# A change to a kernel

A Trainium2 kernel in raw Bass. Each change is traced through the code before it is run; then its result is given, and at the end why.

## The inputs

From the reference program:

~~~python
kernel_name = 'mk_decoder_preln_d1_seqx_r4_f0cea7'
~~~

The reference program's inputs, by name, type and shape:

~~~text
x: float32 [4, 1024, 256]
ctx_768: float32 [4, 77, 192]
L0_attn_W_in: float32 [1088, 256]
L0_attn_dw_weight: float32 [512, 4]
L0_attn_dw_bias: float32 [512]
L0_attn_W_bc: float32 [4096, 512]
L0_attn_W_out: float32 [256, 512]
L0_attn_skip: float32 [512]
L0_attn_A_log: float32 [32, 32]
L0_attn_dt_bias: float32 [32]
L0_xattn_wq: float32 [256, 256]
L0_xattn_bq: float32 [256]
L0_xattn_wk: float32 [192, 256]
L0_xattn_bk: float32 [256]
L0_xattn_wv: float32 [192, 256]
L0_xattn_bv: float32 [256]
L0_xattn_wo: float32 [256, 256]
L0_xattn_bo: float32 [256]
L0_ffn_sW1: float32 [1, 256, 1024]
L0_ffn_sb1: float32 [1, 1024]
L0_ffn_sW2: float32 [1, 1024, 256]
L0_ffn_sb2: float32 [1, 256]
L0_ffn_rW1: float32 [15, 256, 512]
L0_ffn_rb1: float32 [15, 512]
L0_ffn_rW2: float32 [15, 512, 256]
L0_ffn_rb2: float32 [15, 256]
L0_ffn_gW: float32 [256, 15]
L0_ffn_gb: float32 [15]
~~~

## The kernel

This version passes the check below. Parts that the changes do not touch are left out, as marked.

~~~python
from contextlib import ExitStack
import numpy as np
import concourse.bass as bass
from concourse import mybir
F32 = mybir.dt.float32
I32 = mybir.dt.int32
ALU = mybir.AluOpType
ACT = mybir.ActivationFunctionType
AX = mybir.AxisListType
P = 128
B, T, DM = 4, 1024, 256
NTOK = B * T
DI, H, N, DH = 512, 32, 32, 16
KCONV = 4
L = 64
CH = 4
UT = CH * L
NU = NTOK // UT
TT = UT // P
NT = NTOK // P
UPB = T // UT
G, J = 8, 4
LANES = G * CH
EPS_LN, EPS_BC = 1e-5, 1e-8
DT_MIN, DT_MAX, Y_MAX = 1e-4, 0.1, 0.106
class Signal:
    def __init__(self, sem, per):
        self.sem, self.per = sem, per
    def wait(self, eng, u, k):
        eng.wait_ge(self.sem, k if u is None else u * self.per + k)
def constants():
    c = {}
    c["ident"] = np.eye(P, dtype=np.float32)
    jn = np.arange(P) // N
    hn = jn[:, None] * G + np.arange(G)[None]
    c["sel"] = (hn[:, :, None] == np.arange(H)[None, None]).astype(np.float32)
    c["causal"] = (np.arange(L)[None] >= (np.arange(P) % L)[:, None]).astype(np.float32)
    r = np.ones((P, UT), np.float32)
    r[:, ::L] = 0
    c["resetm"] = r
    par = (np.arange(P) // 16) % 2
    c["parity"] = np.stack([par == 0, par == 1], 1).astype(np.float32)
    c["pick"] = np.tile(((np.arange(P) % 32)[:, None, None] == np.arange(4)[None, :, None]).astype(np.float32),
                        (1, 1, SK))
    c["onesz"] = np.tile((np.arange(32)[None] // DQ == np.arange(2)[:, None]).astype(np.float32)[None], (SK, 1, 1))
    c["allones"] = np.ones((P, P), np.float32)
    c["before"] = (np.arange(P)[:, None] < np.arange(P)[None]).astype(np.float32)
    c["thr"] = np.tile(np.arange(NTOK // RT, dtype=np.float32)[None] * RT, (P, 1))
    c["tids"] = np.arange(NRT + 2, dtype=np.float32)[None]
    c["padid"] = (NTOK + (np.arange(P)[:, None] * ZR + np.arange(ZR)[None]) % RT).astype(np.int32)
    c["tokid"] = (np.arange(NT)[None] * P + np.arange(P)[:, None]).astype(np.int32)
    return c
PT = 512
NPASS = NTOK // PT
PA = PT // P
PBANKS = 5
PAD = (KCONV - 1) * B
assert PA == B
def projection_order():
    order = [("xT", 0, k) for k in range(2)]
    for u in range(NPASS):
        order += [("val", u, m) for m in range(4)] + [("par", u, 0)]
        if u > 0:
            order += [("vt", u - 1, b) for b in range(B)]
        if u + 1 < NPASS:
            order += [("xT", u + 1, k) for k in range(2)]
        order += [("gate", u, m) for m in range(4)]
    return order + [("vt", NPASS - 1, b) for b in range(B)]
PRING = projection_order()
PIDX = {k: i for i, k in enumerate(PRING)}
def projections(nc, d, x, st, wbc):
    with ExitStack() as ctx:
        def sb(name, shape, dt=F32):
            return ctx.enter_context(nc.sbuf_tensor("p_" + name, shape, dt))
        def ps(name, shape):
            return ctx.enter_context(nc.psum_tensor("pp_" + name, shape, F32))
        def sem(name):
            return ctx.enter_context(nc.semaphore("p_" + name))
        ident = sb("ident", [P, P])
        win = sb("win", [P, 2, 2 * DI + 2 * H])
        convw = sb("convw", [P, 4, KCONV])
        convb = sb("convb", [P, 4])
        epsln = sb("epsln", [P, 1])
        xt = sb("xt", [P, NPASS, PA, DM])
        bst = sb("bst", [P, NPASS, PA, 6])
        mv = sb("mv", [P, NPASS, PA, 2])
        std = sb("std", [P, NPASS, PA])
        rstd = sb("rstd", [P, NPASS, PA])
        xn = sb("xn", [P, 2, PA, DM])
        xnt = sb("xnt", [P, 2, 2, PT])
        vraw = sb("vraw", [P, 2, 4, PT + PAD])
        cv = sb("cv", [P, 4, PT])
        valt = sb("valt", [P, 2, 4, PT])
        vtok = sb("vtok", [P, 2, B, 2, DI])
        sg = sb("sg", [P, 2, 4, PT])
        rawp = sb("rawp", [2 * H, PT])
        ring = ps("ring", [P, PBANKS, 512])
        w_loaded = sem("w_loaded")
        NW = 4
        init_ready = sem("init_ready")
        x_first = sem("x_first")
        x_in = sem("x_in")
        wbc_in = sem("wbc_in")
# ... lines 104 to 131 left out
            def store_raw(u):
                sp.wait_ge(raw_ready, u + 1)
                for q in range(2):
                    sp.dma_start(st["raw"][q, u // 2, :, (u % 2) * PT:(u % 2 + 1) * PT],
                                 rawp[q * H:(q + 1) * H, :]).then_inc(raw_out, 16)
            def store_sg(u):
                sp.wait_ge(sg_ready, 4 * u + 4)
                for v in range(2):
                    sp.dma_start(st["sg"][2 * u + v], sg[:, u % 2, :, v * UT:(v + 1) * UT]).then_inc(sg_out[u % 2], 16)
            def store_valt(u):
                sp.wait_ge(valt_ready, 4 * u + 4)
                for v in range(2):
                    sp.dma_start(st["valt"][2 * u + v], valt[:, u % 2, :, v * UT:(v + 1) * UT]) \
                        .then_inc(valt_out[u % 2], 16)
            def store_vtok(u):
                sp.wait_ge(vtok_ready, 2 * B * (u + 1))
                for v in range(2):
                    for q in range(2):
                        sp.dma_start(st["vtok"][2 * u + v, q], vtok[v * L:(v + 1) * L, u % 2, :, q, :]) \
                            .then_inc(vtok_out[u % 2], 16)
# ... lines 152 to 182 left out
            def normed_turned(u):
                pe.wait_ge(xn_ready, u + 1)
                for k in range(2):
                    o = put(("xT", u, k))
                    for a in range(PA):
                        mm = pe.transpose(o[:, a * P:(a + 1) * P], xn[:, u % 2, a, k * P:(k + 1) * P], ident[:])
                    mm.then_inc(ring_full, 1)
# ... lines 190 to 202 left out
            def gates(u):
                for m in range(4):
                    o = put(("gate", u, m))
                    for k in range(2):
                        mm = pe.matmul(o, win[:, k, m * P:(m + 1) * P], xnt[:, u % 2, k, :],
                                       start=(k == 0), stop=(k == 1))
                    mm.then_inc(ring_full, 1)
            def values_turned(u):
                pe.wait_ge(valt_ready, 4 * u + 4)
                for b in range(B):
                    o = put(("vt", u, b))
                    for k in range(4):
                        mm = pe.transpose(o[:, k * P:(k + 1) * P],
                                          valt[:, u % 2, k, :].rearrange("p (t b) -> p t b", b=B)[:, :, b], ident[:])
                    mm.then_inc(ring_full, 1)
# ... lines 218 to 227 left out
        def _(act):
            act.wait_ge(init_ready, 1)
            act.wait_ge(stats_ready, 1)
            nc.scalar.activation(std[:, 0], mv[:, 0, :, 1], ACT.Sqrt, bias=epsln[:, 0:1]).then_inc(std_ready, 1)
            def take(key):
                n = PIDX[key]
                act.wait_ge(ring_full, n + 1)
                return ring[:, n % PBANKS, :]
            def normed_turned(u):
                for k in range(2):
                    o = take(("xT", u, k))
                    nc.scalar.copy(xnt[:, u % 2, k, :].rearrange("p (t b) -> p b t", b=B),
                                   o.rearrange("p (b t) -> p b t", b=B)).then_inc(xnt_ready, 1)
# ... lines 241 to 250 left out
            def gates(u):
                if u >= 2:
                    act.wait_ge(sg_out[u % 2], 32 * (u // 2))
                for m in range(4):
                    o = take(("gate", u, m))
                    nc.scalar.activation(sg[:, u % 2, m, :], o, ACT.Silu).then_inc(sg_ready, 1)
            def convolved(u):
                if u >= 2:
                    act.wait_ge(valt_out[u % 2], 32 * (u // 2))
                for m in range(4):
                    act.wait_ge(conv_ready, 4 * u + m + 1)
                    nc.scalar.activation(valt[:, u % 2, m, :], cv[:, m, :], ACT.Silu).then_inc(valt_ready, 1)
            def values_turned(u):
                if u >= 2:
                    act.wait_ge(vtok_out[u % 2], 64 * (u // 2))
                for b in range(B):
                    o = take(("vt", u, b)).rearrange("p (x q e) -> p x q e", q=2, e=DH)
                    for q in range(2):
                        nc.scalar.copy(vtok[:, u % 2, b, q, :].rearrange("p (x q e) -> p x q e", q=2, e=DH)[:, :, q, :],
                                       o[:, :, q, :]).then_inc(vtok_ready, 1)
            normed_turned(0)
            for u in range(NPASS):
                values(u)
                if u == 0:
                    act.wait_ge(stats_ready, 2)
                    nc.scalar.activation(std[:, 1:].rearrange("p u a -> p (u a)"),
                                         mv[:, 1:, :, 1].rearrange("p u a -> p (u a)"), ACT.Sqrt,
                                         bias=epsln[:, 0:1]).then_inc(std_ready, 1)
                else:
                    values_turned(u - 1)
                if u + 1 < NPASS:
                    normed_turned(u + 1)
                gates(u)
                convolved(u)
            values_turned(NPASS - 1)
        @block.vector
        def _(dve):
            V = nc.vector
            V.memset(epsln[:], EPS_LN)
            V.memset(vtok[:], 0.0)
            V.memset(vraw[:, 1, :, PT:], 0.0).then_inc(init_ready, 1)
            dve.wait_ge(init_ready, 1)
            chain = [0]
            def link(ins):
                chain[0] += 1
                ins.then_inc(step, 1)
                dve.wait_ge(step, chain[0])
            def statistics(u0, u1, k):
                for u in range(u0, u1):
                    for a in range(PA):
                        ins = V.bn_stats(bst[:, u, a, :], xt[:, u, a, :])
                link(ins)
                for u in range(u0, u1):
                    for a in range(PA):
                        ins = V.bn_aggr(mv[:, u, a, :], bst[:, u, a, :])
                ins.then_inc(stats_ready, 1)
                dve.wait_ge(std_ready, k)
                link(V.reciprocal(rstd[:, u0:u1], std[:, u0:u1]))
            def normed(u):
                if u >= 2:
                    dve.wait_ge(xnt_ready, 2 * (u - 1))
                for a in range(PA):
                    ins = V.tensor_scalar(xn[:, u % 2, a, :], xt[:, u, a, :], mv[:, u, a, 0:1], rstd[:, u, a:a + 1],
                                          ALU.subtract, ALU.mult)
                ins.then_inc(xn_ready, 1)
            def convolution(u):
                for k in range(4):
                    dve.wait_ge(vraw_ready, 4 * u + k + 1)
                    if u > 0:
                        dve.wait_ge(valt_ready, 4 * (u - 1) + k + 1)
                    link(V.tensor_copy(vraw[:, u % 2, k, 0:PAD], vraw[:, 1 - u % 2, k, PT:PT + PAD]))
                    link(V.tensor_scalar(cv[:, k, :], vraw[:, u % 2, k, PAD:], convw[:, k, 3:4], convb[:, k:k + 1],
                                         ALU.mult, ALU.add))
                    for q in range(3):
                        ins = V.scalar_tensor_tensor(cv[:, k, :], vraw[:, u % 2, k, q * B:q * B + PT],
                                                     convw[:, k, q:q + 1], cv[:, k, :], ALU.mult, ALU.add)
                        if q == 2:
                            ins.then_inc(conv_ready, 1)
                        else:
                            link(ins)
            dve.wait_ge(x_first, 16)
            statistics(0, 1, 1)
            normed(0)
            dve.wait_ge(x_in, 16 * (NPASS - 1))
            statistics(1, NPASS, 2)
            dve.wait_ge(w_loaded, 16 * NW)
            for u in range(NPASS):
                if u + 1 < NPASS:
                    normed(u + 1)
                convolution(u)
GP = G // 2
UQ = NU // B
def mixer(nc, d, st, wbc, x, x1):
    with ExitStack() as ctx:
        def sb(name, shape, dt=F32):
            return ctx.enter_context(nc.sbuf_tensor(name, shape, dt))
        def ps(name, shape):
            return ctx.enter_context(nc.psum_tensor(name, shape, F32))
        def sem(name):
            return ctx.enter_context(nc.semaphore(name))
        ident = sb("ident", [P, P])
        sel = sb("sel", [P, G, H])
        causal = sb("causal", [P, L])
        resetm = sb("resetm", [P, UT])
        wout = sb("wout", [P, 4, DM])
        amat = sb("amat", [P, G])
        nega = sb("nega", [P, G])
        skip = sb("skip", [P, 4])
        one = sb("one", [P, 1])
        epsb = sb("epsb", [P, 1])
        phi = sb("phi", [P, L + 1, 2, 2, LANES])
        dtb = sb("dtb", [P, 1])
        coef = sb("coef", [P, 2, G, UT])
        uu = sb("uu", [P, 2, 2, LANES])
        pinv = sb("pinv", [P, G, UT])
        iqe = sb("iqe", [P, LANES])
        pend = sb("pend", [P, 2, LANES])
        em = sb("em", [P, 2, 2, LANES])
        valt = sb("valt", [P, 2, 4, UT])
        dub = sb("dub", [P, B, DI])
        sg = sb("sg", [P, 4, UT])
        xs = sb("xs", [P, 2, DM])
        bc = sb("bc", [P, GP, 4, 2, UT])
        sq = sb("sq", [P, 2, 2, UT])
        nr = sb("nr", [P, UT])
        pq = sb("pq", [P, 2, UT])
        fb = sb("fb", [P, 2, 2, UT])
        fc = sb("fc", [P, 2, 2, UT])
        m1 = sb("m1", [P, 2, UT])
        m2 = sb("m2", [P, 2, UT])
        km = sb("km", [P, J, UT])
        btt = sb("btt", [P, 2, B, P])
        hc = sb("hc", [P, GP, 2, 2, B, DH])
        hpad = sb("hpad", [P, 2, 2, B, 2 * DH])
        ring = ps("ring", [P, 2, 512])
        ssp = ps("ssp", [P, 512])
        kp = ps("kp", [P, J, 512])
        yp = ps("yp", [P, 512])
        raw_in = sem("raw_in")
        raw_ready = sem("raw_ready")
        dt_ready = sem("dt_ready")
        par_ready = sem("par_ready")
        par_first = sem("par_first")
        par_out = sem("par_out")
        w_loaded = sem("w_loaded")
        NW = 7
        set_ready = sem("set_ready")
        w_in = sem("w_in")
        r_in = sem("r_in")
        pq_in = sem("pq_in")
        iqe_in = sem("iqe_in")
        valt_in = sem("valt_in")
        dub_in = sem("dub_in")
        sg_in = sem("sg_in")
        x_in = sem("x_in")
        x_out = sem("x_out")
        fac_out = sem("fac_out")
        fb_in = sem("fb_in")
        fc_in = sem("fc_in")
        ring_full = sem("ring_full")
        bc_ready = sem("bc_ready")
        sq_ready = sem("sq_ready")
        sums_done = sem("sums_done")
        nr_root = sem("nr_root")
        nr_log = sem("nr_log")
        nr_ready = sem("nr_ready")
        fac_ready = sem("fac_ready")
        coef_ready = sem("coef_ready")
        evolved = sem("evolved")
        ln_ready = sem("ln_ready")
        cum_ready = sem("cum_ready")
        pinv_ready = sem("pinv_ready")
        in_ready = sem("in_ready")
        out_ready = sem("out_ready")
        bt_full = sem("bt_full")
        btt_ready = sem("btt_ready")
        k_full = sem("k_full")
        km_ready = sem("km_ready")
        y_full = sem("y_full")
        post_ready = sem("post_ready")
        hpad_ready = sem("hpad_ready")
        o_full = sem("o_full")
        x1_ready = sem("x1_ready")
        step = sem("dve_step")
        def turns(v):
            return v.rearrange("p (t b) -> p t b", b=B)
        xv = x.rearrange("(b u q t) m -> u b t q m", b=B, q=2, t=L // 2)
        x1v = x1.rearrange("(b u q t) m -> u b t q m", b=B, q=2, t=L // 2)
        def par(u, q):
            return st["par"][u % UQ, q, H * (u // UQ):H * (u // UQ) + H]
        space = phi[:].rearrange("p t i k l -> p (t i k l)")
        ey, th, yv, qa, qi, qp, dt = (space[:, T * i:T * (i + 1)] for i in range(7))
        ones = space[:, 7 * T:7 * T + L]
        rows_of = (yv, dt, th, qa, ey)
        block = ctx.enter_context(nc.Block())
        @block.sync
        def _(sp):
            def heads(v, j):
                return v.rearrange("(j g) t -> j g t", j=J)[j].unsqueeze(0).broadcast_to([N, G, v.shape[-1]])
            def load_coefs(u, i):
                for j in range(J):
                    sp.dma_start(coef[N * j:N * j + N, i], heads(par(u, 3 * i), j)).then_inc(w_in, 16)
            def load_ratio(u):
                for j in range(J):
                    sp.dma_start(pinv[N * j:N * j + N], heads(par(u, 4), j)).then_inc(r_in, 16)
            def load_small(u):
                for q in range(3):
                    sp.dma_start(pq[H * q:H * q + H, u % 2, :], par(u, q)).then_inc(pq_in, 16)
                for j in range(J):
                    sp.dma_start(iqe[N * j:N * j + N, :].rearrange("p (g b) -> p g b", b=B),
                                 heads(par(u, 2)[:, UT - B:UT], j)).then_inc(iqe_in, 16)
            def load_valt(u):
                sp.dma_start(valt[:, u % 2], st["valt"][u]).then_inc(valt_in, 16)
            def load_dub(u):
                sp.dma_start(dub[:], st["vtok"][u].rearrange("q s b m -> (q s) b m")).then_inc(dub_in, 16)
            def load_sg(u):
                sp.dma_start(sg[:], st["sg"][u]).then_inc(sg_in, 16)
            def load_x(u):
                for b in range(B):
                    sp.dma_start(xs[b::B], xv[u, b]).then_inc(x_in, 16)
            def store_x(u):
                sp.wait_ge(x1_ready, u + 1)
                for b in range(B):
                    sp.dma_start(x1v[u, b], xs[b::B]).then_inc(x_out, 16)
            def store_factors(n):
                sp.wait_ge(fac_ready, n + 1)
                sp.dma_start(st["fac"][n], nr[:]).then_inc(fac_out, 16)
            def load_factors(dst, signal, n, c0):
                gp = n % GP
                src = st["fac"][n].rearrange("(c j g i) t -> g j c (i t)", c=4, j=J, g=GP)[gp]
                for j in range(J):
                    sp.dma_start(dst[N * j:N * j + N].rearrange("p c i t -> p c (i t)"),
                                 src[j, c0:c0 + 2].unsqueeze(0).broadcast_to([N, 2, 2 * UT])).then_inc(signal, 16)
            def load_input_factors(n):
                if n > 0:
                    sp.wait_ge(in_ready, n)
                sp.wait_ge(fac_out, 16 * (n + 1))
                load_factors(fb, fb_in, n, 0)
            def load_output_factors(n):
                if n > 0:
                    sp.wait_ge(out_ready, n)
                load_factors(fc, fc_in, n, 2)
# ... lines 493 to 507 left out
            sp.wait_ge(par_first, 16 * 5)
            load_coefs(0, 0)
            load_coefs(0, 1)
            sp.wait_ge(par_ready, UQ)
            for q, src in enumerate(rows_of):
                sp.dma_start(st["par"][1:, q].rearrange("c p t -> p c t"),
                             src[:, UT:].rearrange("p (c t) -> p c t", c=UQ - 1)).then_inc(par_out, 16)
            load_ratio(0)
            sp.wait_ge(set_ready, 2)
            load_small(0)
            sp.wait_ge(par_out, 16 * 5)
            store_factors(0)
            load_input_factors(0)
            load_output_factors(0)
            store_factors(1)
            for u in range(NU):
                n0 = GP * u
                more = u + 1 < NU
                load_input_factors(n0 + 1)
                if u > 0:
                    sp.wait_ge(y_full, n0)
                    load_dub(u)
                load_output_factors(n0 + 1)
                if more:
                    if u > 0:
                        sp.wait_ge(post_ready, n0)
                    load_valt(u + 1)
                store_factors(n0 + 2)
                if more:
                    sp.wait_ge(evolved, u + 1)
                    load_coefs(u + 1, 0)
                load_input_factors(n0 + 2)
                if u > 0:
                    sp.wait_ge(o_full, u)
                    load_sg(u)
                load_output_factors(n0 + 2)
                if more:
                    load_small(u + 1)
                    load_coefs(u + 1, 1)
                if u > 0:
                    store_x(u - 1)
                store_factors(n0 + 3)
                load_input_factors(n0 + 3)
                load_output_factors(n0 + 3)
                if u > 0:
                    sp.wait_ge(x_out, 16 * B * u)
                    load_x(u)
                if more:
                    sp.wait_ge(out_ready, n0 + GP)
                    load_ratio(u + 1)
                    store_factors(n0 + 4)
                    load_input_factors(n0 + 4)
                    load_output_factors(n0 + 4)
                    store_factors(n0 + 5)
            store_x(NU - 1)
            sp.wait_ge(x_out, 16 * B * NU)
        @block.tensor
        def _(pe):
            pe.wait_ge(w_loaded, 16 * NW)
            pe.wait_ge(set_ready, 2)
            def projected(u, gp, i):
                n = GP * u + gp
                p = 4 * n + i
                g, first = 2 * gp + i // 2, 2 * (i % 2)
                if gp == 0 and i == 0:
                    pe.wait_ge(valt_in, 16 * (u + 1))
                if p >= 2:
                    pe.wait_ge(sq_ready, p - 1)
                for v in range(2):
                    for k in range(4):
                        mm = pe.matmul(ring[:, p % 2, v * UT:(v + 1) * UT], wbc[:, k, g, first + v, :], valt[:, u % 2, k, :],
                                       start=(k == 0), stop=(k == 3))
                mm.then_inc(ring_full, 1)
            def summed(u, gp, half):
                n = GP * u + gp
                g = 2 * gp + half
                pe.wait_ge(sq_ready, 4 * n + 2 * half + 2)
                if half == 0 and n > 0:
                    pe.wait_ge(nr_root, n)
                for i in range(2):
                    for v in range(2):
                        c = 2 * i + v
                        mm = pe.matmul(ssp[H * c:H * c + H, 0:UT], sel[:, g, :], sq[:, i, v, :],
                                       start=(half == 0), stop=(half == 1))
                mm.then_inc(sums_done, 1)
            def inputs_turned(u, gp):
                n = GP * u + gp
                pe.wait_ge(in_ready, n + 1)
                if n > 0:
                    pe.wait_ge(km_ready, n)
                for v in range(2):
                    for b in range(B):
                        mm = pe.transpose(kp[:, v, b * P:(b + 1) * P],
                                          turns(bc[:, gp, v].rearrange("p i t -> p (i t)"))[:, :, b], ident[:])
                    mm.then_inc(bt_full, 1)
            def causal_products(u, gp):
                n = GP * u + gp
                pe.wait_ge(out_ready, n + 1)
                pe.wait_ge(btt_ready, 2 * n + 2)
                for b in range(B):
                    for v in range(2):
                        for i in range(2):
                            for j in range(J):
                                r = slice(N * j, N * j + N)
                                mm = pe.matmul(kp[L * i:L * i + L, j, b * L:(b + 1) * L],
                                               turns(bc[r, gp, v, i, :])[:, :, b],
                                               turns(bc[r, gp, 2 + v, i, :])[:, :, b],
                                               start=(v == 0), stop=(v == 1), skip_group_check=True)
                mm.then_inc(k_full, 1)
            def mixed_states(u, gp, more, un, gn):
                n = GP * u + gp
                pe.wait_ge(hpad_ready, 2 * n + 2)
                if gp == 0:
                    pe.wait_ge(dub_in, 16 * (u + 1))
                    if u > 0:
                        pe.wait_ge(x1_ready, u)
                else:
                    pe.wait_ge(post_ready, n)
                for b in range(B):
                    for i in range(2):
                        for v in range(2):
                            for j in range(J):
                                r = slice(N * j, N * j + N)
                                pe.matmul(yp[r, b * L:(b + 1) * L], hpad[r, v, i, b, :],
                                          turns(bc[r, gp, 2 + v, i, :])[:, :, b],
                                          start=(b == 0 and i == 0 and v == 0), stop=False, skip_group_check=True)
                    if b == 0 and more:
                        summed(un, gn, 1)
                for v in range(2):
                    for b in range(B):
                        for j in range(J):
                            q0 = (gp * J + j) * 2 * DH
                            o = yp[N * j:N * j + N, UT + v * P:UT + (v + 1) * P]
                            pe.matmul(o.rearrange("p (i b e) -> p b i e", i=2, b=B)[:, b],
                                      btt[:, v, b, N * j:N * j + N], dub[:, b, q0:q0 + 2 * DH],
                                      start=False, stop=True, skip_group_check=True)
            def mixed_values(u, gp):
                n = GP * u + gp
                pe.wait_ge(km_ready, n + 1)
                for b in range(B):
                    for j in range(J):
                        q0 = (gp * J + j) * 2 * DH
                        mm = pe.matmul(yp[N * j:N * j + N, b * L:(b + 1) * L], dub[:, b, q0:q0 + 2 * DH],
                                       km[:, j, b * L:(b + 1) * L], start=False, stop=True, skip_group_check=True)
                mm.then_inc(y_full, 1)
            def outputs(u):
                pe.wait_ge(post_ready, GP * u + GP)
                for q in range(2):
                    for k in range(4):
                        mm = pe.matmul(yp[:, q * DM:(q + 1) * DM], sg[:, k, q * P:(q + 1) * P], wout[:, k, :],
                                       start=(k == 0), stop=(k == 3), skip_group_check=True)
                mm.then_inc(o_full, 1)
            for gp in range(GP - 1):
                for i in range(4):
                    projected(0, gp, i)
                    if i == 2:
                        summed(0, gp, 0)
                    elif i == 0 and gp > 0:
                        summed(0, gp - 1, 1)
            summed(0, GP - 2, 1)
            for u in range(NU):
                for gp in range(GP):
                    un, gn = (u, GP - 1) if gp == 0 else (u + 1, gp - 1)
                    more = un < NU
                    inputs_turned(u, gp)
                    if more:
                        projected(un, gn, 0)
                        projected(un, gn, 1)
                    if gp == 0 and u > 0:
                        outputs(u - 1)
                    causal_products(u, gp)
                    if more:
                        projected(un, gn, 2)
                        summed(un, gn, 0)
                        projected(un, gn, 3)
                    mixed_states(u, gp, more, un, gn)
                    mixed_values(u, gp)
            outputs(NU - 1)
        @block.scalar
        def _(act):
            act.wait_ge(raw_in, 48)
            nc.scalar.activation(ey, ey, ACT.Exp, bias=dtb[:, 0:1]).then_inc(raw_ready, 1)
            nc.scalar.activation(th, th, ACT.Tanh, scale=0.5).then_inc(raw_ready, 1)
            act.wait_ge(w_loaded, 16 * NW)
            act.wait_ge(set_ready, 2)
            nc.scalar.activation(amat[:], nega[:], ACT.Exp).then_inc(set_ready, 1)
            act.wait_ge(set_ready, 3)
            nc.scalar.mul(nega[:], amat[:], -1.0).then_inc(set_ready, 1)
            act.wait_ge(set_ready, 4)
            def coefs(u):
                act.wait_ge(w_in, 128 * (u + 1))
                for g in range(G):
                    ins = nc.scalar.activation(coef[:, 0, g, :], coef[:, 0, g, :], ACT.Copy, scale=nega[:, g:g + 1])
                ins.then_inc(coef_ready, 1)
            def decays(u):
                act.wait_ge(r_in, 64 * (u + 1))
                for g in range(G):
                    nc.scalar.activation(pinv[:, g, :], pinv[:, g, :], ACT.Ln, bias=one[:, 0:1],
                                         scale=amat[:, g:g + 1]).then_inc(ln_ready, 1)
            def decayed(u):
                act.wait_ge(cum_ready, u + 1)
                nc.scalar.activation(pinv[:], pinv[:], ACT.Exp, scale=-1.0).then_inc(pinv_ready, 1)
            def projected(u, gp, i):
                n = GP * u + gp
                p = 4 * n + i
                g, first = 2 * gp + i // 2, 2 * (i % 2)
                act.wait_ge(ring_full, p + 1)
                o = ring[:, p % 2, :].rearrange("p (v t) -> p v t", v=2)
                nc.scalar.copy(bc[:, gp, first:first + 2, i // 2, :], o).then_inc(bc_ready, 1)
                if p >= 2:
                    act.wait_ge(sums_done, p // 2)
                nc.scalar.activation(sq[:, p % 2], o, ACT.Square).then_inc(sq_ready, 1)
            def norms(u, gp):
                n = GP * u + gp
                act.wait_ge(sums_done, 2 * n + 2)
                if n > 0:
                    act.wait_ge(fac_out, 16 * n)
                nc.scalar.activation(nr[:], ssp[:, 0:UT], ACT.Sqrt).then_inc(nr_root, 1)
                act.wait_ge(nr_root, n + 1)
                nc.scalar.activation(nr[:], nr[:], ACT.Ln, bias=epsb[:, 0:1]).then_inc(nr_log, 1)
                act.wait_ge(nr_log, n + 1)
                nc.scalar.activation(nr[:], nr[:], ACT.Exp, scale=-1.0).then_inc(nr_ready, 1)
            def inputs_turned(u, gp):
                n = GP * u + gp
                if n > 0:
                    act.wait_ge(y_full, n)
                for v in range(2):
                    act.wait_ge(bt_full, 2 * n + v + 1)
                    nc.scalar.copy(btt[:, v], kp[:, v, :].rearrange("p (b m) -> p b m", b=B)).then_inc(btt_ready, 1)
            def states(u, gp):
                if u > 0:
                    act.wait_ge(post_ready, GP * (u - 1) + gp + 1)
                if GP * u + gp >= 1:
                    act.wait_ge(y_full, GP * u + gp)
                for i in range(2):
                    nc.scalar.copy(hpad[:, :, i, :, i * DH:(i + 1) * DH], hc[:, gp, :, i]).then_inc(hpad_ready, 1)
            for gp in range(GP - 1):
                for i in range(4):
                    projected(0, gp, i)
                    if gp > 0 and i == 0:
                        norms(0, gp - 1)
                    if gp == 1 and i == 2:
                        coefs(0)
                        decays(0)
            norms(0, GP - 2)
            decayed(0)
            for u in range(NU):
                for gp in range(GP):
                    un, gn = (u, GP - 1) if gp == 0 else (u + 1, gp - 1)
                    more = un < NU
                    inputs_turned(u, gp)
                    if more:
                        projected(un, gn, 0)
                        projected(un, gn, 1)
                    states(u, gp)
                    if u + 1 < NU:
                        if gp == 2:
                            decays(u + 1)
                        if gp == 3:
                            decayed(u + 1)
                    if more:
                        projected(un, gn, 2)
                        projected(un, gn, 3)
                        norms(un, gn)
                    if gp == 0 and u + 1 < NU:
                        coefs(u + 1)
        @block.vector
        def _(dve):
            V = nc.vector
            chain = [0]
            def mark(ins):
                chain[0] += 1
                ins.then_inc(step, 1)
                return chain[0]
            def need(k):
                dve.wait_ge(step, k)
            def link(ins):
                need(mark(ins))
            def rows(row, t0, g):
                return phi[:, t0:t0 + L, row, :, g * B:(g + 1) * B].rearrange("p t k b -> p k t b")
            def twice(v):
                return turns(v).unsqueeze(1).broadcast_to([P, 2, L, B])
            def split(v):
                return v.rearrange("p k (t b) -> p k t b", b=B)
            def spread(v):
                return v.unsqueeze(len(v.shape)).broadcast_to([*v.shape, DH])
            for i in range(2):
                V.memset(pq[:, i, :], 1.0)
            V.memset(hc[:], 0.0)
            V.memset(hpad[:], 0.0)
            V.memset(one[:], 1.0).then_inc(set_ready, 1)
            V.memset(epsb[:], EPS_BC).then_inc(set_ready, 1)
            def by_chunk(v):
                return v.rearrange("p (c t b) -> p c t b", c=UQ, b=B)
            V.memset(ones, 1.0)
            for c in range(UQ):
                ins = V.memset(by_chunk(qp)[:, c, 0, :], 1.0)
            link(ins)
            dve.wait_ge(raw_ready, 2)
            link(V.tensor_scalar(ey, ey, Y_MAX, None, ALU.min))
            link(V.tensor_scalar(yv, ey, 1.0 / 7, None, ALU.mult))
            for cst in (-1.0 / 6, 1.0 / 5, -1.0 / 4, 1.0 / 3, -1.0 / 2, 1.0):
                link(V.scalar_tensor_tensor(yv, yv, cst, ey, ALU.add, ALU.mult))
            V.tensor_scalar(dt, yv, DT_MIN, DT_MAX, ALU.max, ALU.min).then_inc(dt_ready, 1)
            dve.wait_ge(dt_ready, 1)
            link(V.tensor_scalar(th, th, 0.25, 0.25, ALU.mult, ALU.add))
            link(V.tensor_tensor(yv, dt, th, ALU.mult))
            link(V.tensor_scalar(qa, yv, 1.0, None, ALU.add))
            for c in range(UQ):
                for b in range(B):
                    ins = V.tensor_tensor_scan(by_chunk(qi)[:, c, :, b], by_chunk(qa)[:, c, :, b], ones, 1.0,
                                               ALU.mult, ALU.mult)
            link(ins)
            for c in range(UQ):
                ins = V.tensor_copy(by_chunk(qp)[:, c, 1:, :], by_chunk(qi)[:, c, 0:L - 1, :])
            link(ins)
            for c in range(UQ):
                s = slice(UT * c, UT * c + UT)
                V.tensor_tensor(yv[:, s], dt[:, s], qp[:, s], ALU.mult)
                link(V.reciprocal(th[:, s], qi[:, s]))
                link(V.tensor_tensor(qa[:, s], dt[:, s], th[:, s], ALU.mult))
                V.tensor_tensor(ey[:, s], yv[:, s], qa[:, s], ALU.mult).then_inc(par_ready, 1)
            dve.wait_ge(w_loaded, 16 * NW)
            dve.wait_ge(set_ready, 4)
            dve.wait_ge(par_ready, UQ)
            dve.wait_ge(par_first, 16 * 5)
            dve.wait_ge(par_out, 16 * 5)
            for i in range(2):
                for k in range(2):
                    ins = V.memset(phi[:, 0, i, k, :], 1.0 if i == k else 0.0)
            link(ins)
            last = [None, None]
            def evolve(u, t0, t1):
                if t0 == 0:
                    dve.wait_ge(coef_ready, u + 1)
                    if u > 0:
                        dve.wait_ge(out_ready, GP * u)
                for t in range(t0, t1):
                    made = [None, None]
                    for k in range(2):
                        if t > t0:
                            need(last[k])
                        made[k] = mark(V.tensor_tensor(
                            uu[:, k].rearrange("p i (g b) -> p i g b", b=B),
                            phi[:, t, ::-1, k, :].rearrange("p i (g b) -> p i g b", b=B),
                            coef[:, :, :, t * B:(t + 1) * B], ALU.mult))
                    for k in range(2):
                        need(made[k])
                        ins = V.tensor_tensor(phi[:, t + 1, :, k, :], phi[:, t, :, k, :], uu[:, k], ALU.add)
                        if t + 1 == L and k == 1:
                            ins.then_inc(evolved, 1)
                        else:
                            last[k] = mark(ins)
                need(chain[0])
            def accumulate(u):
                for h in range(2):
                    dve.wait_ge(ln_ready, G * u + B * h + B)
                    v = pinv[:, B * h:B * h + B, :].rearrange("p g (t b) -> p (g t) b", b=B)
                    for b in range(B):
                        ins = V.tensor_tensor_scan(v[:, :, b], resetm[:], v[:, :, b], 0.0, ALU.mult, ALU.add)
                ins.then_inc(cum_ready, 1)
            def factors(n):
                dve.wait_ge(nr_ready, n + 1)
                u = n // GP
                if n % GP == 0:
                    dve.wait_ge(pq_in, 48 * (u + 1))
                V.tensor_tensor(nr[:], nr[:], pq[:, u % 2, :], ALU.mult).then_inc(fac_ready, 1)
            def ends(u):
                dve.wait_ge(pinv_ready, u + 1)
                dve.wait_ge(iqe_in, 64 * (u + 1))
                link(V.tensor_copy(pend[:, 1, :].rearrange("p (g b) -> p g b", b=B), pinv[:, :, UT - B:UT]))
                link(V.tensor_tensor(pend[:, 0], pend[:, 1], iqe[:], ALU.mult))
                link(V.tensor_tensor(em[:], phi[:, L], pend[:].unsqueeze(2).broadcast_to([P, 2, 2, LANES]), ALU.mult))
# ... lines 881 to 953 left out
            def residual(u):
                dve.wait_ge(o_full, u + 1)
                dve.wait_ge(x_in, 16 * B * (u + 1))
                V.tensor_tensor(xs[:], yp[:].rearrange("p (q m) -> p q m", q=2), xs[:], ALU.add).then_inc(x1_ready, 1)
# ... lines 958 to 1004 left out
def attention(nc, d, x, x1):
    st = {k: nc.dram_tensor(k + "_scratch", shape, dt).ap() for k, shape, dt in (
        ("raw", (2, B, H, T), F32), ("sg", (NU, P, 4, UT), F32), ("vtok", (NU, 2, L, B, DI), F32),
        ("valt", (NU, P, 4, UT), F32), ("par", (UQ, 5, P, UT), F32), ("fac", (NU * GP, P, UT), F32))}
    with nc.sbuf_tensor("wbc", [P, 4, G, 4, P], F32) as wbc:
        projections(nc, d, x, st, wbc)
        mixer(nc, d, st, wbc, x, x1)
SK, DC = 77, 192
DQ = DM // 16
XU = 512
XNU = NTOK // XU
XA = XU // P
XF = 3
def cross_ring():
    tiles = [("kT", 0), ("kT", 1), ("v", 0), ("v", 1), ("xT", 0, 0), ("xT", 0, 1), ("q", 0, 0), ("q", 0, 1)]
    for u in range(XNU):
        if u + 1 < XNU:
            tiles += [("xT", u + 1, 0), ("xT", u + 1, 1), ("q", u + 1, 0), ("q", u + 1, 1)]
        tiles.append(("mT", u))
        if u > 0:
            tiles += [("out", u - 1, 0), ("out", u - 1, 1)]
    return tiles + [("out", XNU - 1, 0), ("out", XNU - 1, 1)]
XRING = cross_ring()
XIDX = {k: i for i, k in enumerate(XRING)}
def cross_attention(nc, d, x1, xres, mv2):
    with ExitStack() as ctx:
        def sb(name, shape):
            return ctx.enter_context(nc.sbuf_tensor("x_" + name, shape, F32))
        def ps(name, shape):
            return ctx.enter_context(nc.psum_tensor("xp_" + name, shape, F32))
        def sem(name):
            return ctx.enter_context(nc.semaphore("x_" + name))
# ... lines 1037 to 1073 left out
        NW = 16
# ... lines 1075 to 1124 left out
            def put(key):
                i = XIDX[key]
                if i >= 2:
                    taken, k = emptied[XRING[i - 2]]
                    pe.wait_ge(taken, k)
                return ring[:, i % 2, :]
            def normed_turned(u, k):
                pe.wait_ge(xn_ready, u + 1)
                o = put(("xT", u, k))
                for a in range(XA):
                    mm = pe.transpose(o[:, a * P:(a + 1) * P], xn[:, a, k * P:(k + 1) * P], ident[:])
                mm.then_inc(ring_full, 1)
            def queries(u, m):
                pe.wait_ge(xnt_ready, 2 * u + 2)
                o = put(("q", u, m))
                for k in range(2):
                    mm = pe.matmul(o, wq[:, k, m * P:(m + 1) * P], xnt[:, k, :], start=(k == 0), stop=(k == 1))
                mm.then_inc(ring_full, 1)
# ... lines 1143 to 1155 left out
            def largest_turned(u):
                pe.wait_ge(mx_ready, 4 * u + 4)
                o = put(("mT", u))
                for a in range(XA):
                    mm = pe.transpose(o[:, a * P:(a + 1) * P], mx[:, a].rearrange("p r e -> p (r e)"), ident[:])
                mm.then_inc(ring_full, 1)
# ... lines 1162 to 1241 left out
        def _(act):
            act.wait_ge(w_loaded, 16 * NW)
            act.wait_ge(set_ready, 5)
            def take(key):
                i = XIDX[key]
                act.wait_ge(ring_full, i + 1)
                return ring[:, i % 2, :]
            def roots(n0, n1, count):
                act.wait_ge(stat_ready, count)
                nc.scalar.activation(std[:, n0:n1], mv[:, n0:n1, 1], ACT.Sqrt, bias=epsln[:, 0:1]) \
                    .then_inc(std_ready, 1)
            def normed_turned(u, k):
                o = take(("xT", u, k))
                nc.scalar.copy(xnt[:, k, :], o).then_inc(xnt_ready, 1)
            def queries(u, m):
                o = take(("q", u, m))
                nc.scalar.activation(qt[:, u % 2, m, :], o, ACT.Identity, bias=bq[:, m:m + 1]).then_inc(qt_ready, 1)
            for m in range(2):
                o = take(("kT", m))
                nc.scalar.activation(kraw[:, m].rearrange("p b s -> p (b s)"), o[:, 0:B * SK], ACT.Identity,
                                     bias=bk[:, m:m + 1]).then_inc(kraw_ready, 1)
            for i in range(2):
                o = take(("v", i))
# ... lines 1265 to 1274 left out
            for u in range(XNU):
# ... lines 1276 to 1284 left out
                for k in range(4):
# ... lines 1286 to 1288 left out
                    for r in range(4):
                        nc.scalar.activation(pt[:, k % 2, r, :], sc[0:SK, r, :], ACT.Exp, scale=DQ ** -0.5) \
                            .then_inc(pt_ready, 1)
        @block.vector
        def _(dve):
            V = nc.vector
            chain = [0]
            def link(ins):
                chain[0] += 1
                ins.then_inc(chain_ready, 1)
                dve.wait_ge(chain_ready, chain[0])
# ... lines 1300 to 1317 left out
            def roots(n0, n1, count):
                dve.wait_ge(std_ready, count)
                link(V.reciprocal(rstd[:, n0:n1], std[:, n0:n1]))
# ... lines 1321 to 1331 left out
            def largest(u, a):
                dve.wait_ge(s_full, 4 * u + a + 1)
                if a == 0 and u > 0:
                    dve.wait_ge(ring_full, XIDX[("mT", u - 1)] + 1)
                V.tensor_reduce(mx[:, a, :, 0:4], sc[:, :, 0:4 * SK].rearrange("p r (q k) -> p r q k", q=4),
                                AX.X, ALU.max).then_inc(mx_ready, 1)
            def divided(u, m):
                dve.wait_ge(o_done, 4 * u + 2 * m + 2)
                link(V.reciprocal(rec[:], sump[:]))
                V.tensor_tensor(ot[:, u % 2, m, :], op[:], rec[:], ALU.mult).then_inc(ot_ready, 1)
            def residual(u, i):
                dve.wait_ge(ring_full, XIDX[("out", u, i)] + 1)
                n = XA * u + 2 * i
                V.tensor_tensor(xres[:, n:n + 2, :], ring[:, XIDX[("out", u, i)] % 2, :]
                                .rearrange("p (a m) -> p a m", a=2), xres[:, n:n + 2, :], ALU.add) \
                    .then_inc(x2_ready, 1)
            def next_stats(u, i, count):
                dve.wait_ge(x2_ready, 2 * u + i + count)
                n0, n1 = XA * u + 2 * i, XA * u + 2 * (i + count)
                for n in range(n0, n1):
                    ins = V.bn_stats(bst2[:, n, :], xres[:, n, :])
                link(ins)
                for n in range(n0, n1):
                    V.bn_aggr(mv2[:, n, :], bst2[:, n, :])
# ... lines 1356 to 1386 left out
NE, TOPK, FF = 15, 3, 512
RT = 256
NRT = (TOPK * NTOK + NE * (RT - 1)) // RT
NROW = (NRT + 2) * RT
XP = 24
XW = DM + 2
NFILL = 16
ZR = NROW // P // NFILL
NB = NTOK // 512
def experts(nc, d, xres, mv, out):
    with ExitStack() as ctx:
        def sb(name, shape, dt=F32):
            return ctx.enter_context(nc.sbuf_tensor("f_" + name, shape, dt))
        def ps(name, shape):
            return ctx.enter_context(nc.psum_tensor("fp_" + name, shape, F32))
        def sem(name):
            return ctx.enter_context(nc.semaphore("f_" + name))
        xg = nc.dram_tensor("xg_scratch", (NROW, XW), F32).ap()
        ident = sb("ident", [P, P])
        before = sb("before", [P, P])
# ... lines 1407 to 1458 left out
        NW = 9
# ... lines 1460 to 1519 left out
            def load_weights(t, par):
                e = sp.value_load(te[0:1, bass.ds(t, 1)], min_val=0, max_val=NE - 1)
                sp.dma_start(w1[:, par], d["W1"][bass.ds(e, 1)].rearrange("a (k p) f -> p (a k) f", p=P)) \
                    .then_inc(w_in[par], 16)
                sp.dma_start(w2[:, par], d["W2"][bass.ds(e, 1)].rearrange("a (k p) f -> p (a k) f", p=P)) \
                    .then_inc(w_in[par], 16)
                sp.dma_start(b1[:, par], d["b1"][bass.ds(e, 1)].rearrange("a p f -> p (a f)")).then_inc(w_in[par], 16)
            def load_rows(t, par):
                sp.dma_start(xr[:, par], xgv[t]).then_inc(xr_in[par], 16)
# ... lines 1529 to 1615 left out
            def gates_turned(n, nb, bank):
                for a in range(4):
                    mm = pe.transpose(hp[0:NE + 1, bank, a * P:(a + 1) * P], gate[:, 4 * nb + a, :], ident[:])
                mm.then_inc(gt_full, 1)
            def gate_bias(n, nb, alone):
                pe.wait_ge(gt_ready, n + 1)
                for a in range(4):
                    mm = pe.matmul(yp[:, 2 * (nb % 2) + a // 2, (a % 2) * DM:(a % 2 + 1) * DM],
                                   gt[:, n % 2, a * P:(a + 1) * P], b2[:],
                                   start=(alone and a % 2 == 0), stop=True, skip_group_check=True)
                mm.then_inc(b_done, 1)
# ... lines 1627 to 1669 left out
            def turn(par):
                for k in range(2):
                    for a in range(2):
                        mm = pe.transpose(yp[:, 2 + par, k * RT + a * P:k * RT + (a + 1) * P],
                                          xr[:, par, a, k * P:(k + 1) * P], ident[:])
                mm.then_inc(xrt_full, 1)
# ... lines 1676 to 1698 left out
        def _(act):
            act.wait_ge(eps_ready, 1)
            nc.scalar.activation(std[:], mv[:, :, 1], ACT.Sqrt, bias=epsln[:, 0:1]).then_inc(std_ready, 1)
            for i in range(NT):
                act.wait_ge(xt_full, i + 1)
# ... lines 1704 to 1706 left out
            for r in range(2):
                act.wait_ge(lgt_full, r + 1)
                nc.scalar.activation(lgt[:, r, :], yp[:, 2 + r, :], ACT.Identity, bias=gb[:, 0:1]).then_inc(lgt_ready, 1)
            act.wait_ge(ws_in, 96)
            def hidden(e, nb):
                if nb > 0:
                    act.wait_ge(y_done, 2 * (nb - 1) + e + 1)
                for f in range(4):
                    act.wait_ge(h_full, 4 * (2 * nb + e) + f + 1)
                    nc.scalar.activation(hT[:, e, f, :], hp[:, f, :], ACT.Gelu,
                                         bias=bs1[:, e, f:f + 1]).then_inc(h_ready, 1)
            def gates_turned(n, bank):
                act.wait_ge(gt_full, n + 1)
                if n >= 2:
                    act.wait_ge(b_done, n - 1)
                nc.scalar.copy(gt[:, n % 2, :], hp[0:NE + 1, bank, :]).then_inc(gt_ready, 1)
# ... lines 1723 to 1728 left out
            act.wait_ge(cent_ready, 1)
            nc.scalar.activation(lg[:], lg[:], ACT.Exp).then_inc(prob_ready, 1)
            hidden(0, 1)
            act.wait_ge(cum_full, 1)
# ... lines 1733 to 1744 left out
            def turned(par):
                nc.scalar.copy(xrt[:, par], yp[:, 2 + par, :].rearrange("p (k t) -> p k t", k=2)) \
                    .then_inc(xrt_ready, 1)
            act.wait_ge(xrt_full, 1)
            turned(0)
            with act.Fori(0, NRT // 2) as i:
                for par in range(2):
                    t = 2 * i + par
                    act.wait_ge(yr_full, t + 1)
                    for f in range(4):
                        act.wait_ge(hr_full, t * 4 + f + 1)
                        nc.scalar.activation(hT[:, par, f, 0:RT], hp[:, f, 0:RT], ACT.Gelu,
                                             bias=b1[:, par, f:f + 1]).then_inc(hr_ready, 1)
                    act.wait_ge(xrt_full, t + 2)
                    turned(1 - par)
        @block.vector
        def _(dve):
            V = nc.vector
            chain = [0]
            def link(ins):
                chain[0] += 1
                ins.then_inc(step, 1)
                dve.wait_ge(step, chain[0])
# ... lines 1768 to 1786 left out
            def per(v, k):
                return v.unsqueeze(2).broadcast_to([P, v.shape[1], k])
            def each(v, k):
                return v.unsqueeze(1).broadcast_to([v.shape[0], k, v.shape[1]])
            def accumulate(nb):
                xr4 = xres[:, 4 * nb:4 * nb + 4, :].rearrange("p (b a) m -> p b (a m)", b=2)
                V.tensor_tensor(xr4, yp[:, 2 * (nb % 2):2 * (nb % 2) + 2, :], xr4, ALU.add).then_inc(y_used, 1)
# ... lines 1794 to 1846 left out
            def weighted(t, par, i):
                dve.wait_ge(xr_in[par], i * 16 + 16)
                V.tensor_copy(meta[:, par], xr[:, par, :, DM:DM + 2]).then_inc(meta_ready, 1)
                dve.wait_ge(meta_ready, t + 1)
                dve.wait_ge(yr_full, t + 3)
                for a in range(2):
                    V.tensor_scalar(yr[:, par, a, :], yp[:, par, a * DM:(a + 1) * DM], meta[:, par, a, 1:2], None,
                                    ALU.mult).then_inc(yr_ready, 1)
# ... lines 1855 to 1860 left out
def program(nc, d, out):
    x1 = nc.dram_tensor("x1_scratch", (NTOK, DM), F32).ap()
    attention(nc, d, d["x"].rearrange("b t m -> (b t) m"), x1)
    with nc.sbuf_tensor("xres", [P, NT, DM], F32) as xres, nc.sbuf_tensor("mv2", [P, NT, 2], F32) as mv2:
        cross_attention(nc, d, x1, xres, mv2)
        experts(nc, d, xres, mv2, out)
def layouts(inputs):
# ... lines 1868 to 1881 left out
    r["dt_bias_b"] = np.tile(np.asarray(inputs["L0_attn_dt_bias"])[rows], B)[:, None]
# ... lines 1883 to 1886 left out
    r["bo"] = np.tile(np.asarray(inputs["L0_xattn_bo"])[None], (P, 1))
# ... lines 1888 to 1900 left out
def kernel(**inputs):
# ... lines 1902 to 1907 left out
    for name, a in layouts(inputs).items():
        arrays[f"in_{name}_dram"] = a
        args[name] = nc.dram_tensor(f"in_{name}_dram", a.shape, _mybir.dt.from_np(a.dtype), kind="ExternalInput").ap()
    out = nc.dram_tensor("out_0_dram", (B, T, DM), F32, kind="ExternalOutput").ap()
# ... lines 1912 to 1915 left out
~~~

## The check

Each version is built for the chip and then run in the instruction-level simulator with its race detector on. The run must end, and the outputs must be finite and agree with the reference within bounds. A version can fail by a data race, a semaphore race, a deadlock, NaN or inf, wrong values, a read of memory that it has not written, or a refusal by the build. The simulator fills memory that was never written with NaN and refuses most reads of bytes that still belong to an earlier tile.

## Change 1, to the kernel above

~~~diff
--- before.py
+++ after.py
@@ -411,6 +411,7 @@
         bc_ready = sem("bc_ready")
         sq_ready = sem("sq_ready")
         sums_done = sem("sums_done")
+        nr_square = sem("nr_square")
         nr_root = sem("nr_root")
         nr_log = sem("nr_log")
         nr_ready = sem("nr_ready")
@@ -583,7 +584,7 @@
                 g = 2 * gp + half
                 pe.wait_ge(sq_ready, 4 * n + 2 * half + 2)
                 if half == 0 and n > 0:
-                    pe.wait_ge(nr_root, n)
+                    pe.wait_ge(nr_square, n)
                 for i in range(2):
                     for v in range(2):
                         c = 2 * i + v
@@ -688,6 +689,7 @@
             act.wait_ge(raw_in, 48)
             nc.scalar.activation(ey, ey, ACT.Exp, bias=dtb[:, 0:1]).then_inc(raw_ready, 1)
             nc.scalar.activation(th, th, ACT.Tanh, scale=0.5).then_inc(raw_ready, 1)
+            nc.scalar.preload_act_table_set("natural_log_exp_and_others")
             act.wait_ge(w_loaded, 16 * NW)
             act.wait_ge(set_ready, 2)
             nc.scalar.activation(amat[:], nega[:], ACT.Exp).then_inc(set_ready, 1)
@@ -722,7 +724,9 @@
                 act.wait_ge(sums_done, 2 * n + 2)
                 if n > 0:
                     act.wait_ge(fac_out, 16 * n)
-                nc.scalar.activation(nr[:], ssp[:, 0:UT], ACT.Sqrt).then_inc(nr_root, 1)
+                nc.scalar.activation(nr[:], ssp[:, 0:UT], ACT.Ln).then_inc(nr_square, 1)
+                act.wait_ge(nr_square, n + 1)
+                nc.scalar.activation(nr[:], nr[:], ACT.Exp, scale=0.5).then_inc(nr_root, 1)
                 act.wait_ge(nr_root, n + 1)
                 nc.scalar.activation(nr[:], nr[:], ACT.Ln, bias=epsb[:, 0:1]).then_inc(nr_log, 1)
                 act.wait_ge(nr_log, n + 1)
~~~

### Trace

1. The hunks in order:
   - Hunk 1 adds the semaphore `nr_square` in `mixer`.
   - Hunk 2: `summed` on TensorE, for `half == 0 and n > 0`, waits on `nr_square` at n instead of `nr_root` at n. This guards PSUM `ssp`.
   - Hunk 3 adds `nc.scalar.preload_act_table_set("natural_log_exp_and_others")` between the Tanh and the first `w_loaded` wait.
   - Hunk 4: in `norms`, Sqrt of `ssp[:, 0:UT]` into `nr` becomes Ln into `nr` (inc `nr_square`), a wait for n + 1, then Exp in place with scale 0.5 (inc `nr_root`).

2. Semaphore `nr_square`: does any other code increment it? Only the new Ln does, once per `norms`. Calls run n = 0, 1, 2 (the prologue's `norms(0, gp - 1)` for gp 1 and 2, then `norms(0, GP - 2)`), next n = 3 from (u=0, gp=0), and so on to n = 63, since NU = 16 and GP = 4. After call n the value is n + 1, and `act.wait_ge(nr_square, n + 1)` is met by that very Ln. One incrementer, in one order. One more semaphore is small against the 256 on the core, of which some are reserved.

3. `ssp` reuse: may `summed(n, 0)` start while ScalarE still reads `ssp`? The only reader is now the Ln, and its completion makes `nr_square` n + 1. For n = 1 TensorE waits for 1, which is Ln 0 done; for n = 63 it waits for 63, which is Ln 62. The Exp touches only SBUF `nr`. The guard `pe.wait_ge(nr_square, n)` covers the read exactly.

4. `nr` in place: Ln writes, the Exp reads after `nr_square` n + 1, the second Ln after `nr_root` n + 1, the last Exp after `nr_log` n + 1. VectorE's `factors` waits for `nr_ready` n + 1. Before the first write, `act.wait_ge(fac_out, 16 * n)` shows that the store of n - 1 has landed. For n = 1 that is 16, one DMA.

5. Could the earlier release or the extra instruction make a cycle? TensorE needs Ln n-1. That needs `sums_done` 2n and `fac_out` 16(n-1), which are earlier products, the same as for the old Sqrt. The release comes at the same place in ScalarE's queue. No new edge goes backwards.

6. Preload: which functions follow it? In this block, Exp, Copy, Ln and Square, and one `nc.scalar.mul`. The Trainium skill says `natural_log_exp_and_others` holds both exp and ln, and that cheap functions are filler in every set. Tanh and the first Exp come before it. The Trainium skill does not describe this builder call; it has no operand in memory, so nothing in the printed lines refuses it.

7. The value fed to the new Ln: is every element of `ssp[:, 0:UT]` positive? The old code took Sqrt, where 0 is harmless, and added `epsb` only in the following Ln. The new Ln has no bias. `ssp` is filled by `pe.matmul(ssp[H * c:H * c + H, 0:UT], sel[:, g, :], sq[:, i, v, :], start=(half == 0), stop=(half == 1))` with g = 2·gp + half. So for each n only two values of g contribute.

8. Contents of `sel`: `hn = jn[:, None] * G + np.arange(G)[None]`, with jn = 0..3 and G = 8. Column h of `sel[:, g, :]` is nonzero only for h = 8·j + g. For gp = 0, g = 0 and 1 give h in {0, 8, 16, 24} and {1, 9, 17, 25}. That is 8 of the 32 columns; the other 24 are all zero. With four c blocks, 96 of 128 partitions of `ssp` receive an exact 0.0 across all 256 columns. The middle trip gp = 2 fills h = 4, 5, 12, 13, 20, 21, 28, 29; gp = 3 fills 6, 7 and so on. 24 zero rows per block remain on every trip, because `start` at half 0 overwrites what was there.

9. Are these zero rows ever used? `load_factors` splits the rows as `(c j g i)` and takes `[gp]`, so head = 8j + 2gp + i: only the 8 nonzero ones. The zero rows still pass through all of `nr`. Formerly they went Sqrt 0 = 0, Ln(1e-8) = -18.4, Exp = 1e8, finite.

10. Now: Ln(0) = -inf is written to `nr` for 96 partitions at n = 0. The Exp with scale 0.5 gives exp(-inf) = 0, and the rest is as before, so the final outputs would hardly change. On the live rows exp(0.5·ln s) equals the square root up to the table error. But the intermediate `nr` holds infinities, and the check covers inf met on the way.

11. The -inf is certain on every schedule, at the first `norms(0, 0)`; no ordering fault or refusal was found ahead of it. The remaining doubt is whether the simulator objects to an infinity that the next instruction turns to 0. The forecast is a non-finite value at the first Ln of `ssp`.

Verdict before the run: it produces NaN or inf (chance of passing: 24 in 100).

### Result

The version produced NaN or inf.

~~~text
NonfiniteError: dt.float32@ssp_set:[[512, 128], [1, 256]]_acted has 24576 nonfinite elements, 75%
~~~

## Trying a fix

Steps 7, 8 and 10 found it: `ssp_set` over [[512, 128], [1, 256]] is `ssp[:, 0:UT]`, and 96 zero rows × 256 columns are the message's 24576 elements, 75% of 32768. The unbiased Ln needs a positive floor, small beside the live sums: the square of `EPS_BC`.

~~~diff
--- before.py
+++ after.py
@@ -358,5 +358,5 @@
         skip = sb("skip", [P, 4])
         one = sb("one", [P, 1])
-        epsb = sb("epsb", [P, 1])
+        epsb = sb("epsb", [P, 2])
         phi = sb("phi", [P, L + 1, 2, 2, LANES])
         dtb = sb("dtb", [P, 1])
@@ -725,5 +725,5 @@
                 if n > 0:
                     act.wait_ge(fac_out, 16 * n)
-                nc.scalar.activation(nr[:], ssp[:, 0:UT], ACT.Ln).then_inc(nr_square, 1)
+                nc.scalar.activation(nr[:], ssp[:, 0:UT], ACT.Ln, bias=epsb[:, 1:2]).then_inc(nr_square, 1)
                 act.wait_ge(nr_square, n + 1)
                 nc.scalar.activation(nr[:], nr[:], ACT.Exp, scale=0.5).then_inc(nr_root, 1)
@@ -801,5 +801,6 @@
             V.memset(hpad[:], 0.0)
             V.memset(one[:], 1.0).then_inc(set_ready, 1)
-            V.memset(epsb[:], EPS_BC).then_inc(set_ready, 1)
+            V.memset(epsb[:, 1:2], EPS_BC * EPS_BC)
+            V.memset(epsb[:, 0:1], EPS_BC).then_inc(set_ready, 1)
             def by_chunk(v):
                 return v.rearrange("p (c t b) -> p c t b", c=UQ, b=B)
~~~

On a zero row the Ln gives about -36.8, the Exp 1e-8, and the last Exp about 5e7, all finite. A live sum changes by only 1e-16. The new memset precedes the counted one on VectorE, and `set_ready` keeps its counts; ScalarE waits for 2 before any `norms`. The tile grows by 4 bytes per partition. What remains is a fault hidden behind the first Ln, in the preloaded table set or the accuracy; neither looks likely. Chance of passing: 88 in 100.

The patched version passed the check.

The run confirms that the floor under the first Ln removes the nonfinite values, and that the preload and the rewritten root pass the check; the patched version was not run on a chip. The patch cures the fault, with no wait added. It gives up exactness for live sums near 1e-16 or below, and the unused rows now end near 5e7, not 1e8. A smaller constant in `epsb[:, 1:2]` would disturb less.

## Why change 1 failed

The rule that no activation result may be nonfinite, even in rows that nobody uses, comes from the check and the message. Before the change, Sqrt took the zeros, and its Ln came after with `bias=epsb[:, 0:1]`.

A chip would likely not be harmed (not run): `load_factors` reads only rows 8j + 2gp + i of each block, and the Trainium skill's page on ScalarE has exp(-Inf) = 0 measured.

The trace in hindsight. The forecast was right. Steps 7 to 10 decided it, and they hold. Step 8 took the contents of `sel` from `constants()`, while its load stands in left-out lines; the 75% bears it out. Step 6 left the preload call open; the build accepted it, and the patched version passed with it. The doubt in step 11, whether the simulator objects to an infinity that the next instruction turns to 0, is settled: it reports the Ln output itself.

To carry over. When a square root is rewritten as Exp of half a Ln, check whether any element of the operand, padding and unused rows included, can be exactly 0, because the epsilon of a later Ln no longer comes first.
